# A change to a kernel

A Trainium2 kernel in raw Bass. Each change is traced through the code before it is run; then its result is given, and at the end why.

## The inputs

From the reference program:

~~~python
kernel_name = 'mk_conv_attn_hybrid_d4_conv_nchw512_r4_86b449'
~~~

The reference program's inputs, by name, type and shape:

~~~text
x: float32 [16, 128, 32, 32]
L0_conv_conv_w: float32 [128, 8, 3, 3]
L0_conv_bn1_gamma: float32 [128]
L0_conv_bn1_beta: float32 [128]
L0_conv_bn2_gamma: float32 [128]
L0_conv_bn2_beta: float32 [128]
L0_conv_prelu_a: float32 [128]
L1_conv_w_qkv: float32 [384, 128]
L1_conv_w_dw: float32 [384, 1, 5, 5]
L1_conv_w_pw: float32 [48, 8, 8]
L1_conv_w_proj: float32 [128, 256]
L1_conv_bn_gamma: float32 [128]
L1_conv_bn_beta: float32 [128]
L2_attn_wq_s: float32 [128, 128]
L2_attn_wk_s: float32 [128, 128]
L2_attn_wv_r: float32 [128, 32]
L2_attn_wq_r: float32 [128, 128]
L2_attn_wk_ret: float32 [16, 16]
L2_attn_w_out: float32 [128, 128]
L2_ffn_router_w: float32 [11, 128]
L2_ffn_W1: float32 [6, 128, 341]
L2_ffn_b1: float32 [6, 341]
L2_ffn_W2: float32 [6, 341, 128]
L2_ffn_b2: float32 [6, 128]
L3_attn_Wq: float32 [128, 4096]
L3_attn_bq: float32 [4096]
L3_attn_Wk: float32 [128, 1024]
L3_attn_bk: float32 [1024]
L3_attn_Wv: float32 [128, 1024]
L3_attn_bv: float32 [1024]
L3_attn_Wo: float32 [1024, 128]
L3_attn_bo: float32 [128]
L3_ffn_gate_w: float32 [1, 128, 8]
L3_ffn_experts: float32 [8, 128, 128]
~~~

## The kernel

This version passes the check below. Parts that the changes do not touch are left out, as marked.

~~~python
from contextlib import ExitStack
import concourse.bass as bass
from concourse import mybir
F32 = mybir.dt.float32
BF16 = mybir.dt.bfloat16
ALU = mybir.AluOpType
ACT = mybir.ActivationFunctionType
AX = mybir.AxisListType
C = 128
B = 16
HW = 32
N = HW * HW
T = B * N
CH = 512
NCH = T // CH
EPS = 1e-5
class Chain:
    def __init__(self, eng, sem, base=0):
        self.eng, self.sem, self.base, self.n = eng, sem, base, 0
    def __call__(self, ins):
        self.n += 1
        ins.then_inc(self.sem, 1)
        self.eng.wait_ge(self.sem, self.base + self.n)
# ... lines 24 to 33 left out
    def sb(self, name, shape, dt=F32):
        return self.ctx.enter_context(self.nc.sbuf_tensor(f"{self.tag}_{name}", shape, dt))
    def ps(self, name, shape, dt=F32):
        return self.ctx.enter_context(self.nc.psum_tensor(f"{self.tag}_{name}", shape, dt))
    def sem(self, name):
        self.sems.append(self.nc.alloc_semaphore(f"{self.tag}_{name}"))
        return self.sems[-1]
# ... lines 41 to 54 left out
        s = m.sem("step")
# ... lines 56 to 79 left out
        Y = m.sb("Y", [C, T])
# ... lines 81 to 96 left out
        vec = m.sem("vec")
        act = m.sem("act")
        pe_s = m.sem("pe")
# ... lines 100 to 306 left out
SIDE = 36
# ... lines 308 to 310 left out
NF = len(PLACES)
# ... lines 312 to 315 left out
MARGIN = 1
# ... lines 317 to 326 left out
        for t, (py, px) in enumerate(PATTERN):
# ... lines 328 to 336 left out
def wait_if(eng, sem, value):
    if not isinstance(value, int) or value > 0:
        eng.wait_ge(sem, value)
# ... lines 340 to 360 left out
def phase_linatt(nc, K, D, X):
    with Mem(nc, "la") as m:
# ... lines 363 to 396 left out
        pool, vec = m.sem("pool"), m.sem("vec")
        const_ready, pad_zero, wagg_ready = m.sem("const_ready"), m.sem("pad_zero"), m.sem("wagg_ready")
# ... lines 399 to 408 left out
        def window(u, p, dy, dx, rows=HW):
# ... lines 410 to 428 left out
        with nc.Block() as block:
# ... lines 430 to 609 left out
            def _(v):
# ... lines 611 to 613 left out
                step(v.tensor_tensor(wpq[:, :], pwt[:, 0, :, :].rearrange("p j c -> p (j c)"), K["mask8"][:, :], ALU.mult))
# ... lines 615 to 625 left out
                    step(v.tensor_copy(densel[:, s, 16 * s:16 * s + 16], K["mask8"][:, 0:C:HD]))
# ... lines 627 to 633 left out
                        v.tensor_tensor(num_w[w][:, :], vkp[step[1]][:, 0:C], K["mask8"][:, :], ALU.mult)
# ... lines 635 to 666 left out
                def batch(b, u, last):
                    first = isinstance(b, int) and b == 0
# ... lines 669 to 682 left out
            def _(a):
# ... lines 684 to 696 left out
                def chunk(b, c, last):
                    a.wait_ge(acc_ready, acc_aggregate(b, last) + c + 1)
                    part, h = c // 2, c % 2
# ... lines 700 to 746 left out
def phase_linatt_norm(nc, K, D, X):
    with Mem(nc, "lan") as m:
# ... lines 749 to 752 left out
        S, T0, V = (cv[:, i:i + 1] for i in range(3))
# ... lines 754 to 756 left out
        pool, vec = m.sem("pool"), m.sem("vec")
        W = 2 * N
        NT = T // W
# ... lines 760 to 801 left out
def over(eng, total, step, r=2, peel=1):
# ... lines 803 to 812 left out
    def __init__(self, m, K, X, r=2):
        self.K, self.X, self.r = K, X, r
# ... lines 815 to 882 left out
def phase_attn_prep(nc, K, D, X):
    R = 4
    with Mem(nc, "ap") as m:
# ... lines 886 to 891 left out
        part = [m.sb(f"part{w}", [C, 2, 3, CH], BF16) for w in range(R)]
# ... lines 893 to 896 left out
        pw = m.ps("pw", [C, C])
        w_in, pool, m_ready, w_ready, wu_mm = (m.sem(x) for x in ("w_in", "pool", "m_ready", "w_ready", "wu_mm"))
        vec = m.sem("vec")
        z_ready, uv_ready, high, left1, mid, low = (m.sem(x) for x in ("z_ready", "uv_ready", "high", "left1", "mid", "low"))
# ... lines 901 to 903 left out
        with nc.Block() as block:
# ... lines 905 to 930 left out
                def step(n, w, last):
                    ln.gpsimd(g, n, w % 2)
                    if not isinstance(n, int) or n > 1:
                        lows(n - 2, (w - 2) % R)
# ... lines 935 to 938 left out
            def _(pe):
# ... lines 940 to 943 left out
                def step(n, u, last):
                    ln.tensor_back(pe, n, u)
                    if ahead(n):
                        ln.tensor_front(pe, n + 2, u)
                    pe.wait_ge(ln.saved, n + 1)
                    for z, w in enumerate((wq, wk)):
                        wait_if(pe, left1, 2 * n - 1 + z)
                        pe.matmul(pz[z][:, :], w[:, :], xc[u][:, :], start=True, stop=True).then_inc(z_ready, 1)
                    for h in range(2):
                        wait_if(pe, uv_saved, 2 * n - 1 + h)
                        for r in range(2):
                            k = 2 * h + r
                            done = pe.matmul(puv[h][:, r, :], xc[u][:, k * C:(k + 1) * C], wuv[:, :], start=True, stop=True)
                        done.then_inc(uv_ready, 1)
# ... lines 958 to 969 left out
                def step(n, w, last):
                    u = w % 2
                    wait_if(v, uv_ready, 2 * n - 2)
                    ln.vector_save(v, n, xc[u][:, :])
                    if not isinstance(n, int) or n > 0:
                        results(n - 1, (w - 1) % R)
                    if ahead(n):
                        ln.vector_stats(v, n + 2, u)
# ... lines 978 to 993 left out
                def step(n, w, last):
                    if not isinstance(n, int) or n > 0:
                        mids(n - 1, (w - 1) % R)
                    if not last:
                        ln.scalar(a, n + 1, (w + 1) % 2)
                    if ahead(n, 3):
                        ln.sync(a, n + 3, (w + 1) % 2)
                    for z in range(2):
                        a.wait_ge(z_ready, 2 * n + z + 1)
                        wait_if(a, z_out[w], 16 // R * (n - w))
                        a.activation(part[w][:, z, 0, :], pz[z][:, :], ACT.Copy, scale=SCALE if z == 0 else 1.0).then_inc(high, 1)
# ... lines 1005 to 1050 left out
def phase_attn(nc, K, D, X):
# ... lines 1052 to 1056 left out
    with Mem(nc, "at") as m:
# ... lines 1058 to 1075 left out
        S = [m.ps(f"S{u}", [C, CH]) for u in range(RING)]
        num = m.ps("num", [C, CH])
        den = m.ps("den", [C, CH])
        w_in, const_ready = m.sem("w_in"), m.sem("const_ready")
# ... lines 1080 to 1097 left out
        def side_at(b, what, last=False):
# ... lines 1099 to 1110 left out
        def side_free(b, at):
# ... lines 1112 to 1115 left out
            before = SIDE0 if is_first(b) else SIDE3 if tail else SIDE1 if isinstance(b, int) and b == 1 else SIDE2
# ... lines 1117 to 1121 left out
        with nc.Block() as block:
            @block.sync
            def _(sp):
# ... lines 1125 to 1131 left out
                def rows(b, u, z):
# ... lines 1133 to 1147 left out
                def slot(b, u, last):
# ... lines 1149 to 1170 left out
            def _(g):
                for u in range(2):
                    g.memset(ko[u][KQ:KM, :, :], 1.0).then_inc(const_ready, 1)
                def pair(b, i):
# ... lines 1175 to 1178 left out
                def retrieve(b, h, part, tokens):
                    done = (0, 1, 4, 7, 7, 9, 10)[part]
# ... lines 1181 to 1215 left out
                def slot(b, u, last):
# ... lines 1217 to 1230 left out
            def _(pe):
                pe.wait_ge(w_in, 16)
                pe.wait_ge(const_ready, 2)
                def fill(w, b, u, free, bank):
# ... lines 1235 to 1294 left out
                def slot(b, u, last):
                    first = is_first(b)
                    at = 0
# ... lines 1298 to 1319 left out
            def _(v):
# ... lines 1321 to 1366 left out
                def slot(b, u, last):
                    first = is_first(b)
                    at = 0
# ... lines 1370 to 1383 left out
            def _(a):
# ... lines 1385 to 1409 left out
                def slot(b, u, last):
                    first = is_first(b)
# ... lines 1412 to 1429 left out
def phase_norm(nc, K, X, Y, tag, tokens=None):
    with Mem(nc, tag) as m:
        R = 4
# ... lines 1433 to 1443 left out
                def step(n, u, last):
                    if tokens is None:
                        ln.scalar(a, n, u)
                        return
                    wait_if(a, tok_out[u], 16 // R * (n - u))
                    ln.scalar(a, n, u)
                    a.wait_ge(ln.xt_ready, n + 1)
                    a.dma_start(tokens[bass.ds(n * CH, CH), :].rearrange("(r p) c -> p r c", p=C), ln.xt[u][:, :, :])\
                     .then_inc(tok_out[u], 16)
# ... lines 1453 to 1458 left out
                def step(n, u, last):
                    ln.tensor_back(pe, n, u)
                    if ahead(n, R):
                        ln.tensor_front(pe, n + R, u)
# ... lines 1463 to 1467 left out
                def step(n, u, last):
                    ln.vector_save(v, n, Y[:, bass.ds(n * CH, CH)])
                    if ahead(n, R):
                        ln.vector_stats(v, n + R, u)
# ... lines 1472 to 1484 left out
        for j, part in enumerate(parts):
            w[i, j] = part / 6
    return w
def phase_router(nc, K, D, Y, wcol, b2w):
    with Mem(nc, "rt") as m:
# ... lines 1490 to 1506 left out
        w_in, vec, pe_s, act, rev_ready = (m.sem(x) for x in ("w_in", "vec", "pe", "act", "rev_ready"))
        mean_ready, max_ready, wt_ready, w11_ready, ew_ready = (
            m.sem(x) for x in ("mean_ready", "max_ready", "wt_ready", "w11_ready", "ew_ready"))
        NM, SUM, V1, V2, R1, S = (cv[:, i:i + 1] for i in range(6))
        with nc.Block() as block:
# ... lines 1512 to 1516 left out
            def _(g):
                g.iota(rev[:, :], pattern=[[-1, NP11]], base=NP11, channel_multiplier=0,
                       allow_small_or_imprecise_dtypes=True).then_inc(rev_ready, 1)
            @block.tensor
            def _(pe):
                pe.wait_ge(w_in, 64)
                pe.wait_ge(mean_ready, 1)
                pe.matmul(pl[:, :], mean[:, :], rw[:, :], start=True, stop=True).then_inc(pe_s, 1)
                pe.wait_ge(w11_ready, 1)
                pe.transpose(pt[:, :], t1[:, :], K["ident"][0:B, 0:B]).then_inc(pe_s, 1)
# ... lines 1527 to 1529 left out
                pe.matmul(p6[:, :], pw6[:, :], wT[:, :], start=True, stop=True).then_inc(pe_s, 1)
                pe.wait_ge(ew_ready, 1)
                pe.matmul(pb[:, :], b2[:, :], ew[:, :], start=True, stop=True).then_inc(pe_s, 1)
            @block.scalar
            def _(a):
                a.wait_ge(max_ready, 1)
                a.activation(p[:, :], pl[:, :], ACT.Exp, bias=NM, accum_out=SUM).then_inc(act, 1)
            @block.vector
            def _(v):
# ... lines 1539 to 1544 left out
                v.wait_ge(pe_s, 1)
# ... lines 1546 to 1564 left out
                v.wait_ge(pe_s, 2)
                step(v.tensor_copy(wT[:, :], pt[:, :]))
                v.sem_inc(wt_ready, 1)
                v.wait_ge(pe_s, 3)
# ... lines 1569 to 1573 left out
                v.wait_ge(pe_s, 4)
                step(v.tensor_copy(b2w[:, :], pb[:, :]))
def phase_ffn(nc, K, D, X, Y, wcol, b2w):
    R = 4
    LEAD = 2
    with Mem(nc, "ff") as m:
# ... lines 1580 to 1589 left out
        with nc.Block() as block:
# ... lines 1591 to 1596 left out
            def _(pe):
# ... lines 1598 to 1603 left out
                def batch(b, u, last):
                    pe.wait_ge(w2_ready, b + 1)
                    for j in range(ITEMS):
# ... lines 1607 to 1614 left out
                        done = pe.matmul(po[half][:, :], w2s[u][:, f, :], hs[j % R][:, :],
# ... lines 1616 to 1630 left out
            def _(v):
                v.wait_ge(w_in, 48)
                def scale(b, u):
                    wait_if(v, h_used, ITEMS * (b - 1))
                    v.tensor_tensor(w2s[u][:, :, :], w2[:, :, :],
                                    wcol[:, :, bass.ds(b, 1)].to_broadcast([C, FT, C]), ALU.mult).then_inc(w2_ready, 1)
# ... lines 1637 to 1648 left out
def phase_gqa(nc, K, D, X, Y):
    GH = G8 * H4
    TL = N // C
    with Mem(nc, "gq") as m:
# ... lines 1653 to 1678 left out
        w_in, vec, prep_mm, xs_ready, ks_ready, prep_done = (m.sem(x) for x in ("w_in", "vec", "prep_mm", "xs_ready", "ks_ready", "prep_done"))
# ... lines 1680 to 1685 left out
        with nc.Block() as block:
            @block.sync
            def _(sp):
                for dst, src in ((wk, "Wk"), (wqT, "WqT"), (wvT, "WvT"), (wo, "Wo")):
                    sp.dma_start(dst[:, :, :], D[src]).then_inc(w_in, 16)
                for dst, src in ((bkT, "bkT"), (bvT, "bvT"), (bqT, "bqT"), (bo, "bo")):
                    sp.dma_start(dst[:, :], D[src]).then_inc(w_in, 16)
                def step(b, u, last):
                    wait_if(sp, s_mm, b - 1)
                    sp.dma_start(ys[u][:, :], Y[:, bass.ds(b * N, N)]).then_inc(y_in[u], 16)
                over(sp, B, step)
            @block.tensor
            def _(pe):
# ... lines 1699 to 1714 left out
                pe.matmul(pc[:, :], K["ones"][:, :], bk_[:, :, :].rearrange("p i b -> p (i b)"), start=True, stop=True).then_inc(prep_mm, 1)
# ... lines 1716 to 1723 left out
                def sums(b):
                    pe.wait_ge(w_ready, b + 1)
                    pe.matmul(pws[:, :, :], K["ones"][:, :], sc[:, :, :], start=True, stop=True).then_inc(ws_mm, 1)
# ... lines 1727 to 1729 left out
                def step(b, u, last):
                    if not isinstance(b, int) or b + 2 < B:
                        scores(b + 2, u)
                    pe.wait_ge(a_ready, b + 1)
                    for h in range(2):
                        wait_if(pe, x_ready, 2 * b - 1 + h)
                        pe.matmul(po[h][:, :], A[u][:, :], Y[:, bass.ds(b * N + h * CH, CH)], start=True, stop=True).then_inc(o_mm, 1)
                    if not last:
                        sums(b + 1)
# ... lines 1739 to 1745 left out
            def _(v):
# ... lines 1747 to 1773 left out
                def below_max(b, st):
# ... lines 1775 to 1779 left out
                    st(v.reduce_max(red[:, :], scv, AX.X))
                    v.tensor_tensor(scv, scv, red[:, :].rearrange("p (t o) -> p t o", o=1).to_broadcast([C, TL * H4, G8]),
                                    ALU.subtract).then_inc(sub_ready2, 1)
                def weights(b, st):
                    v.wait_ge(e_ready, b + 1)
                    st(v.reduce_sum(red[:, :], scv, AX.X))
                    st(v.reciprocal(red[:, :], red[:, :]))
                    v.tensor_tensor(scv, scv, red[:, :].rearrange("p (t o) -> p t o", o=1).to_broadcast([C, TL * H4, G8]),
                                    ALU.mult).then_inc(w_ready, 1)
                def mixing(b, u, st):
                    v.wait_ge(ws_mm, b + 1)
                    st(v.reduce_sum(wsum[:, :], pws[:, :, :].rearrange("p t (h g) -> p g (t h)", g=G8), AX.X))
                    st(v.tensor_tensor(mix[:, :, :], vo[:, :, :], wsum[:, :].rearrange("p (g o) -> p g o", o=1).to_broadcast([C, G8, C]), ALU.mult))
                    st(v.tensor_mul(bt[:, :], bvo[:, :], wsum[:, :]))
                    wait_if(v, o_mm, 2 * b - 2)
                    st(v.reduce_sum(A[u][:, :], mix[:, :, :].rearrange("p g n -> p n g"), AX.X))
                    st(v.reduce_sum(bias[u][:, :], bt[:, :], AX.X))
                    st(v.tensor_add(bias[u][:, :], bias[u][:, :], bo[:, :]))
                    v.sem_inc(a_ready, 1)
                st = Chain(v, dstep)
                below_max(0, st)
                weights(0, st)
                FIRST = st.n
                def step(b, u, last):
                    st = Chain(v, dstep, NW * b + FIRST)
                    if not last:
                        below_max(b + 1, st)
                    mixing(b, u, st)
                    if not last:
                        weights(b + 1, st)
                        assert st.n == NW
                    for h in range(2):
                        v.wait_ge(o_mm, 2 * b + h + 1)
                        xb = X[:, bass.ds(b * N + h * CH, CH)]
                        v.scalar_tensor_tensor(xb, po[h][:, :], bias[u][:, :], xb, ALU.add, ALU.add).then_inc(x_ready, 1)
                over(v, B, step)
E8 = 8
ITERS = 8
TOP = N // E8
NT = T // C
# ... lines 1820 to 1882 stand in the diff
                                 zeros[:, :, :]).then_inc(zero_out, 16)
                sp.wait_ge(zero_out, 16 * (NT // 16))
# ... lines 1885 to 1979 stand in the diff
                step(v.tensor_tensor(cg[:, :, :], tmp[:, :, :], bc_t(uu[:, :]), ALU.mult))
                step(v.tensor_tensor(tmp[:, :, :], bc_t(ss[:, :]), tmp[:, :, :], ALU.subtract))
                step(v.tensor_tensor(tmp[:, :, :], tmp[:, :, :], bc_t(uu[:, :]), ALU.mult))
                step(v.tensor_scalar(tmp[:, :, :], tmp[:, :, :], -1.0, 1.0, ALU.mult, ALU.add))
# ... lines 1984 to 2059 stand in the diff
        ew = m.sb("ew", [C, E8, C])
        got = m.sb("got", [C, E8, C])
        gotT = m.sb("gotT", [C, E8, C])
        give = m.sb("give", [C, E8, C])
        rows = [m.sb(f"rows{u}", [C, TI, C]) for u in range(4)]
        pt = [m.ps(f"pt{u}", [C, C]) for u in range(2)]
        po = [m.ps(f"po{u}", [C, C]) for u in range(2)]
        px = [[m.ps(f"px{u}{h}", [C, 4, C]) for h in range(2)] for u in range(2)]
        e_in, got_in = m.sem("e_in"), m.sem("got_in")
        t_ready, t_saved, o_mm, o_saved, added = (m.sem(x) for x in ("t_ready", "t_saved", "o_mm", "o_saved", "added"))
        rows_in = [m.sem(f"rows_in{u}") for u in range(4)]
        out = [m.sem("out0"), m.sem("out1")]
        x_mm, x_ready = m.sem("x_mm"), m.sem("x_ready")
        with nc.Block() as block:
            @block.gpsimd
            def _(g):
                for e in range(E8):
                    g.indirect_dma_start(got[:, e, :], None, D["tokens"], bass.IndirectOffsetOnAxis(ap=ids[:, e:e + 1], axis=0))\
                     .then_inc(got_in, 16)
                for e in range(E8):
                    g.wait_ge(o_saved, e + 1)
                    if e:
                        g.wait_ge(added, 16 * e)
                    g.indirect_dma_start(D["res"], bass.IndirectOffsetOnAxis(ap=places[:, e:e + 1], axis=0), give[:, e, :], None,
                                         compute_op=ALU.add).then_inc(added, 16)
            @block.sync
            def _(sp):
                sp.dma_start(ew[:, :, :], D["experts"]).then_inc(e_in, 16)
                sp.wait_ge(added, 16 * E8)
                def step(b, u, last):
                    wait_if(sp, x_mm, 2 * b - 6)
                    sp.dma_start(rows[u][:, :, :], D["res"].rearrange("(p t) c -> p t c", p=C)[:, bass.ds(b * TI, TI), :])\
                      .then_inc(rows_in[u], 16)
                over(sp, B, step, 4)
            @block.tensor
            def _(pe):
                for e in range(E8):
                    pe.wait_ge(got_in, 16 * E8)
                    wait_if(pe, t_saved, e - 1)
                    pe.transpose(pt[e % 2][:, :], got[:, e, :], K["ident"][:, :]).then_inc(t_ready, 1)
# ... lines 2100 to 2104 left out
                def step(b, u, last):
                    pe.wait_ge(rows_in[u], 4 * (b - u) + 16)
                    for h in range(2):
                        wait_if(pe, x_ready, 2 * b + h - 3)
                        for r in range(4):
                            done = pe.transpose(px[u % 2][h][:, r, :], rows[u][:, 4 * h + r, :], K["ident"][:, :])
                        done.then_inc(x_mm, 1)
                over(pe, B, step, 4)
            @block.vector
            def _(v):
# ... lines 2115 to 2117 left out
                for e in range(E8):
                    v.wait_ge(o_mm, e + 1)
                    v.tensor_scalar(give[:, e, :], po[e % 2][:, :], ws[:, e:e + 1], None, ALU.mult).then_inc(o_saved, 1)
                def step(b, u, last):
                    for h in range(2):
                        v.wait_ge(x_mm, 2 * b + h + 1)
                        xb = X[:, bass.ds(b * N + h * CH, CH)]
                        v.tensor_tensor(xb, xb, px[u][h][:, :, :].rearrange("p r c -> p (r c)"), ALU.add).then_inc(x_ready, 1)
                over(v, B, step)
            @block.scalar
            def _(a):
                def step(b, u, last):
                    a.wait_ge(x_ready, 2 * b + 2)
                    a.dma_start(D["out"][bass.ds(b, 1)].rearrange("o c n -> c (o n)"), X[:, bass.ds(b * N, N)]).then_inc(out[u], 16)
# ... lines 2132 to 2134 left out
def build(nc, D):
    with ExitStack() as ctx:
        def sb(name, shape, dt=F32):
            return ctx.enter_context(nc.sbuf_tensor(name, shape, dt))
        K = {"ident": sb("ident", [C, C]), "ones": sb("ones", [C, C]),
             "neghalf": sb("neghalf", [C, C]), "mask8": sb("mask8", [C, C]),
             "eps": sb("eps", [C, 4]), "negone": sb("negone", [C, 4]),
             "stats": sb("bnstats", [C, NCH, 6])}
        X = sb("X", [C, T])
# ... lines 2144 to 2154 left out
        with Mem(nc, "ffn") as m:
            Y = m.sb("Y", [C, T])
# ... lines 2157 to 2160 left out
        with Mem(nc, "gqa") as m:
            Y = m.sb("Y", [C, T])
            phase_norm(nc, K, X, Y, "n3")
            phase_gqa(nc, K, D, X, Y)
        with Mem(nc, "moe") as m:
            Y = m.sb("Y", [C, T])
            ids, places = (m.sb(x, [C, E8], mybir.dt.int32) for x in ("ids", "places"))
            ws = m.sb("ws", [C, E8])
# ... lines 2169 to 2216 left out
    arrays, D = {}, {}
    for name, a in data.items():
        arrays[f"in_{name}_dram"] = a
        D[name] = nc.dram_tensor(f"in_{name}_dram", a.shape, mybir.dt.from_np(a.dtype), kind="ExternalInput").ap()
# ... lines 2221 to 2224 left out
~~~

## The check

Each version is built for the chip and then run in the instruction-level simulator with its race detector on. The run must end, and the outputs must be finite and agree with the reference within bounds. A version can fail by a data race, a semaphore race, a deadlock, NaN or inf, wrong values, a read of memory that it has not written, or a refusal by the build. The simulator fills memory that was never written with NaN and refuses most reads of bytes that still belong to an earlier tile.

## Change 1, to the kernel above

~~~diff
--- before.py
+++ after.py
@@ -1820,63 +1820,78 @@
 CLIP = 1e-10
 def phase_route(nc, K, D, Y, ids, places, ws):
     with Mem(nc, "sk") as m:
-        gw = m.sb("gw", [C, 4, C])
+        gw = m.sb("gw", [C, 32])
         gT = [m.sb(f"gT{u}", [C, CH]) for u in range(2)]
         G = m.sb("G", [C, NT, E8])
+        GE = m.sb("GE", [C, E8, NT])
         tmp = m.sb("tmp", [C, NT, E8])
+        tmpE = m.sb("tmpE", [C, E8, NT])
         cg = m.sb("cg", [C, NT, E8])
-        mask = m.sb("mask", [C, NT, E8], BF16)
-        oneb = m.sb("oneb", [C, C], BF16)
-        lower = m.sb("lower", [C, C], BF16)
         uu = m.sb("uu", [C, NT])
         ss = m.sb("ss", [C, NT])
         vv = m.sb("vv", [C, E8])
         part = m.sb("part", [C, E8])
-        thr = m.sb("thr", [C, E8], mybir.dt.int32)
-        cand = m.sb("cand", [C, E8], mybir.dt.int32)
-        bit = m.sb("bit", [C, E8], mybir.dt.int32)
-        cnt = m.sb("cnt", [C, E8])
-        need = m.sb("need", [C, E8])
-        tot = m.sb("tot", [C, NT, E8])
-        cum = m.sb("cum", [C, E8, NT])
-        zero = m.sb("zero", [C, NT])
-        slot, token = m.sb("slot", [C, 1]), m.sb("token", [C, C])
-        before = m.sb("before", [C, E8, NT])
-        onehot = m.sb("onehot", [C, E8, NT])
-        upto = m.sb("upto", [C, E8, NT])
-        wE = m.sb("wE", [C, E8, NT])
-        onehotT = m.sb("onehotT", [C, E8, C])
-        rows = m.sb("rows", [C, E8, 2, C])
-        tile_of, base, rank, tok = (m.sb(x, [C, E8]) for x in ("tile_of", "base", "rank", "tok"))
-        sel = m.sb("sel", [C, E8, C])
         zeros = m.sb("zeros", [C, 16, C])
-        pcn = m.ps("pcn", [C, 16, E8])
-        pp = [m.ps(f"pp{h}", [C, 64, E8]) for h in range(2)]
-        pq = [m.ps(f"pq{h}", [C, 64, E8]) for h in range(2)]
-        pw = [m.ps(f"pw{h}", [C, 64, E8]) for h in range(2)]
-        pr = m.ps("pr", [C, E8])
+        cgK = m.sb("cgK", [C, E8, 16, E8])
+        cgL = m.sb("cgL", [C, N])
+        emask = m.sb("emask", [C, E8])
+        same_e = m.sb("same_e", [C, C])
+        earlier = m.sb("earlier", [C, C])
+        token_sum = m.sb("token_sum", [C, C], BF16)
+        chunk = m.sb("chunk", [C, C])
+        ext = m.sb("ext", [C, 2], BF16)
+        slot, slots = m.sb("slot", [C, 1]), m.sb("slots", [C, C])
+        place = m.sb("place", [C, N])
+        cand = m.sb("cand", [C, 1], mybir.dt.int32)
+        miss = m.sb("miss", [C, 1], mybir.dt.int32)
+        count = m.sb("count", [C, 1])
+        ties = m.sb("ties", [C, 1])
+        need, need_here, first, end = (m.sb(x, [C, 1]) for x in ("need", "need_here", "first", "end"))
+        junk = m.sb("junk", [C, N], BF16)
+        chosen = m.sb("chosen", [C, N])
+        tie = m.sb("tie", [C, N])
+        rank = m.sb("rank", [C, N])
+        chosen_b, rank_b, code_b = (m.sb(x, [C, N], BF16) for x in ("chosen_b", "rank_b", "code_b"))
+        here = m.sb("here", [C, C])
+        onehot = m.sb("onehot", [C, E8, C], BF16)
+        where = m.sb("where", [C, E8, 2])
+        local, pos, code, wden = (m.sb(x, [C, E8]) for x in ("local", "pos", "code", "wden"))
+        low = m.sb("low", [C, E8], mybir.dt.int32)
+        high = m.sb("high", [C, E8], mybir.dt.int32)
+        fr = [m.ps(f"fr{u}", [C, 2, CH]) for u in range(2)]
+        fw = [m.ps(f"fw{u}", [C, 2, CH]) for u in range(2)]
+        pp = [fr[0][:, u, :] for u in range(2)]
+        pq = [fr[1][:, u, :] for u in range(2)]
+        pr = fw[0][:, 0, 0:E8]
+        cgT = fw[1]
+        pcn = fw[0][:, 1, :]
         g_in, const_ready, pool = m.sem("g_in"), m.sem("const_ready"), m.sem("pool")
         g_copied, g_tp = m.sem("g_copied"), m.sem("g_tp")
-        g_mm, g_saved, vec, pe_s, v_ready = (m.sem(x) for x in ("g_mm", "g_saved", "vec", "pe", "v_ready"))
+        g_mm, g_saved, vec = (m.sem(x) for x in ("g_mm", "g_saved", "vec"))
+        sum_mm, part_ready = m.sem("sum_mm"), m.sem("part_ready")
         zero_out = m.sem("zero_out")
+        masks_ready = m.sem("masks_ready")
+        cgK_ready, cgT_ready, cgL_ready = (m.sem(x) for x in ("cgK_ready", "cgT_ready", "cgL_ready"))
         bisect_mm, bisect_vec = m.sem("bisect_mm"), m.sem("bisect_vec")
+        ties_ready, first_ties, chosen_ready, chosen_copied, token_mm = (
+            m.sem(x) for x in ("ties_ready", "first_ties", "chosen_ready", "chosen_copied", "token_mm"))
+        rank_ready, rank_copied, first_slots, code_ready = (
+            m.sem(x) for x in ("rank_ready", "rank_copied", "first_slots", "code_ready"))
+        onehot_ready, where_mm, where_read, found_mm, found_read = (
+            m.sem(x) for x in ("onehot_ready", "where_mm", "where_read", "found_mm", "found_read"))
         def bc_e(v8):
             return v8.rearrange("p (o e) -> p o e", o=1).to_broadcast([C, NT, E8])
         def bc_t(v):
             return v.rearrange("p (t o) -> p t o", o=1).to_broadcast([C, NT, E8])
-        found = (*pp, *pq)
-        def flat(bank):
-            return bank[:, :, :].rearrange("p t e -> p (t e)")
-        def bc_n(v8):
-            return v8.rearrange("p (e o) -> p e o", o=1).to_broadcast([C, v8.shape[-1], C])
+        def flat(pair):
+            return pair[:, :, :].rearrange("p h n -> p (h n)")
         BITS = 30
         NG4 = NCH // 4
         with nc.Block() as block:
             @block.sync
             def _(sp):
                 sp.wait_ge(const_ready, 1)
-                for j in range(4):
-                    sp.dma_start(gw[:, j, 32 * j:32 * j + E8], D["gate_w"]).then_inc(g_in, 16)
+                sp.dma_start(gw[:, 0:E8], D["gate_w"]).then_inc(g_in, 16)
                 sp.wait_ge(const_ready, 2)
                 for k in range(NT // 16):
                     sp.dma_start(D["res"].rearrange("(p t) c -> p t c", p=C)[:, 16 * k:16 * k + 16, :],
@@ -1885,95 +1900,117 @@
             @block.gpsimd
             def _(g):
                 step = Chain(g, pool)
-                step(g.memset(gw[:, :, :], 0.0))
+                step(g.memset(gw[:, :], 0.0))
                 g.sem_inc(const_ready, 1)
-                step(g.memset(oneb[:, :], 1.0))
-                step(g.memset(lower[:, :], 1.0))
-                step(g.memset(zero[:, :], 0.0))
                 step(g.memset(zeros[:, :, :], 0.0))
                 step(g.iota(slot[:, :], pattern=[[0, 1]], base=0, channel_multiplier=1, allow_small_or_imprecise_dtypes=True))
-                step(g.iota(token[:, :], pattern=[[1, C]], base=0, channel_multiplier=0, allow_small_or_imprecise_dtypes=True))
-                step(g.affine_select(out=lower[:, :], in_=lower[:, :], pattern=[[1, C]], base=-1,
-                                     channel_multiplier=-1, compare_op=ALU.is_ge, fill=0.0))
+                step(g.iota(slots[:, :], pattern=[[1, C]], base=0, channel_multiplier=0, allow_small_or_imprecise_dtypes=True))
+                step(g.iota(chunk[:, :], pattern=[[1, 16], [0, E8]], base=0, channel_multiplier=0, allow_small_or_imprecise_dtypes=True))
+                step(g.iota(place[:, :], pattern=[[1, N]], base=0, channel_multiplier=0, allow_small_or_imprecise_dtypes=True))
                 g.sem_inc(const_ready, 1)
+                g.wait_ge(masks_ready, 1)
+                g.affine_select(out=earlier[:, :], in_=same_e[:, :], pattern=[[1, C]], base=-1,
+                                channel_multiplier=-1, compare_op=ALU.is_ge, fill=0.0).then_inc(masks_ready, 1)
             @block.tensor
             def _(pe):
-                pe.wait_ge(g_in, 64)
-                pe.wait_ge(const_ready, 2)
+                pe.wait_ge(g_in, 16)
                 def step(n, u, last):
                     wait_if(pe, g_copied, n - 1)
                     for j in range(4):
-                        done = pe.matmul(pp[u][:, :, :].rearrange("p t e -> p (t e)"), gw[:, j, :],
-                                         Y[:, bass.ds((4 * n + j) * CH, CH)], start=(j == 0), stop=(j == 3))
+                        done = pe.matmul(pp[u][32 * j:32 * j + 32, :], gw[:, :],
+                                         Y[:, bass.ds((4 * n + j) * CH, CH)], start=True, stop=True)
                     done.then_inc(g_mm, 1)
                     if not isinstance(n, int) or n:
                         tokens(n - 1, 1 - u)
                 def tokens(n, u):
                     pe.wait_ge(g_copied, n + 1)
-                    wait_if(pe, g_saved, n - 1)
+                    wait_if(pe, g_saved, 2 * n - 2)
                     for k in range(4):
-                        done = pe.transpose(pq[u][:, :, :].rearrange("p t e -> p (t e)")[:, k * C:(k + 1) * C],
+                        done = pe.transpose(pq[u][:, k * C:(k + 1) * C],
                                             gT[u][:, k * C:(k + 1) * C], K["ident"][:, :])
                     done.then_inc(g_tp, 1)
                 over(pe, NG4, step, 2, 2)
                 tokens(NG4 - 1, 1)
                 for i in range(ITERS):
-                    pe.wait_ge(v_ready, i + 1)
-                    pe.matmul(pr[:, :], K["ones"][:, :], part[:, :], start=True, stop=True).then_inc(pe_s, 1)
+                    pe.wait_ge(part_ready, i + 1)
+                    pe.matmul(pr, K["ones"][:, :], part[:, :], start=True, stop=True).then_inc(sum_mm, 1)
+                pe.wait_ge(cgK_ready, 1)
+                for k in range(E8):
+                    h, at = k // 4, slice((k % 4) * C, (k % 4 + 1) * C)
+                    done = pe.transpose(cgT[:, h, at], cgK[:, k, :, :].rearrange("p s e -> p (s e)"), K["ident"][:, :])
+                    if k % 4 == 3:
+                        done.then_inc(cgT_ready, 1)
+                pe.wait_ge(masks_ready, 2)
                 with pe.Fori(0, BITS + 1) as i:
                     pe.wait_ge(bisect_vec, i + 1)
-                    for c in range(8):
-                        last = pe.matmul(pcn[:, :, :], oneb[:, :], mask[:, 16 * c:16 * c + 16, :], start=(c == 0), stop=(c == 7))
-                    last.then_inc(bisect_mm, 1)
-                pe.wait_ge(v_ready, ITERS + 1)
+                    pe.matmul(pcn[:, 0:1], same_e[:, :], count[:, :], start=True, stop=True).then_inc(bisect_mm, 1)
+                pe.wait_ge(ties_ready, 1)
+                pe.matmul(pcn[:, 1:2], earlier[:, :], ties[:, :], start=True, stop=True).then_inc(first_ties, 1)
+                pe.wait_ge(chosen_copied, 1)
                 for h in range(2):
-                    pe.matmul(pp[h][:, :, :], lower[:, :], mask[:, 64 * h:64 * h + 64, :], start=True, stop=True)
-                    last = pe.matmul(pq[h][:, :, :], oneb[:, :], mask[:, 64 * h:64 * h + 64, :], start=True, stop=True)
-                last.then_inc(pe_s, 1)
-                pe.wait_ge(v_ready, ITERS + 2)
-                for h in range(2):
-                    pe.matmul(pp[h][:, :, :], lower[:, :], mask[:, 64 * h:64 * h + 64, :], start=True, stop=True)
-                    last = pe.matmul(pq[h][:, :, :], oneb[:, :], mask[:, 64 * h:64 * h + 64, :], start=True, stop=True)
-                last.then_inc(pe_s, 1)
-                pe.wait_ge(v_ready, ITERS + 3)
+                    done = pe.matmul(fr[0][:, h, :], token_sum[:, :], chosen_b[:, h * CH:(h + 1) * CH], start=True, stop=True)
+                done.then_inc(token_mm, 1)
+                pe.wait_ge(rank_ready, 1)
+                pe.matmul(pcn[:, 2:3], earlier[:, :], rank[:, N - 1:N], start=True, stop=True).then_inc(first_slots, 1)
+                pe.wait_ge(onehot_ready, 1)
                 for e in range(E8):
-                    h, at = e // 4, slice((e % 4) * C, (e % 4 + 1) * C)
-                    for bank, source in ((pp, onehot), (pq, upto), (pw, wE)):
-                        last = pe.transpose(flat(bank[h])[:, at], source[:, e, :], K["ident"][:, :])
-                last.then_inc(pe_s, 1)
-                pe.wait_ge(v_ready, ITERS + 4)
+                    done = pe.matmul(cgT[:, 0, 2 * e:2 * e + 2], onehot[:, e, :], ext[:, :], start=True, stop=True)
+                done.then_inc(where_mm, 1)
+                pe.wait_ge(rank_copied, 1)
+                pe.wait_ge(code_ready, 1)
                 for e in range(E8):
-                    last = pe.matmul(flat(found[e // 2])[:, (e % 2) * 2 * C:(e % 2 + 1) * 2 * C], onehotT[:, e, :],
-                                     rows[:, e, :, :], start=True, stop=True)
-                last.then_inc(pe_s, 1)
+                    if e == 1:
+                        pe.wait_ge(where_read, 1)
+                    if e >= 2:
+                        pe.wait_ge(found_read, e - 1)
+                    for bank, row in ((fr[e % 2], rank_b), (fw[e % 2], code_b)):
+                        for h in range(2):
+                            done = pe.matmul(bank[:, h, :], onehot[:, e, :], row[:, h * CH:(h + 1) * CH], start=True, stop=True)
+                    done.then_inc(found_mm, 1)
             @block.scalar
             def _(a):
                 def step(n, u, last):
                     a.wait_ge(g_mm, n + 1)
                     wait_if(a, g_tp, n - 1)
-                    a.copy(gT[u][:, :], pp[u][:, :, :].rearrange("p t e -> p (t e)")).then_inc(g_copied, 1)
+                    a.copy(gT[u][:, :], pp[u]).then_inc(g_copied, 1)
                 over(a, NG4, step)
+                a.wait_ge(cgT_ready, 2)
+                a.copy(cgL[:, CH:N], cgT[:, 1, :]).then_inc(cgL_ready, 1)
+                a.wait_ge(chosen_ready, 1)
+                a.copy(chosen_b[:, :], chosen[:, :]).then_inc(chosen_copied, 1)
+                a.wait_ge(rank_ready, 1)
+                a.copy(rank_b[:, :], rank[:, :]).then_inc(rank_copied, 1)
             @block.vector
             def _(v):
+                step = Chain(v, vec)
+                step(v.reduce_sum(emask[:, :], K["ident"][:, :].rearrange("p (s e) -> p e s", e=E8), AX.X))
+                v.tensor_copy(same_e[:, :].rearrange("p (s e) -> p s e", e=E8),
+                              emask[:, :].rearrange("p (o e) -> p o e", o=1).to_broadcast([C, 16, E8])).then_inc(masks_ready, 1)
+                step(v.tensor_copy(token_sum[:, :], K["mask8"][:, :]))
+                v.wait_ge(const_ready, 2)
+                step(v.tensor_tensor(chunk[:, :], chunk[:, :], K["mask8"][:, :], ALU.mult))
+                step(v.reduce_sum(first[:, :], chunk[:, :], AX.X))
+                step(v.tensor_scalar(ext[:, 0:1], first[:, :], 1.0 / E8, None, ALU.mult))
                 def save(n, u, last):
                     v.wait_ge(g_tp, n + 1)
+                    gates = pq[u].rearrange("p (k j x) -> p j k x", j=4, x=32)[:, :, :, 0:E8]
                     v.tensor_scalar(G[:, bass.ds(16 * n, 16), :].rearrange("p (j k) e -> p j k e", k=4),
-                                    pq[u][:, :, :].rearrange("p t e -> p (t e)")
-                                    .rearrange("p (k j x) -> p j k x", j=4, x=32)[:, :, :, 0:E8],
-                                    CLIP, None, ALU.max).then_inc(g_saved, 1)
+                                    gates, CLIP, None, ALU.max).then_inc(g_saved, 1)
+                    for_e = pq[u].rearrange("p (k j x) -> p x j k", j=4, x=32)[:, 0:E8, :, :]
+                    v.tensor_scalar(GE[:, :, bass.ds(16 * n, 16)].rearrange("p e (j k) -> p e j k", k=4),
+                                    for_e, CLIP, None, ALU.max).then_inc(g_saved, 1)
                 over(v, NG4, save)
-                v.wait_ge(g_saved, NG4)
-                step = Chain(v, vec)
-                gt = G[:, :, :].rearrange("p t e -> p e t")
+                v.wait_ge(g_saved, 2 * NG4)
                 for i in range(ITERS):
                     if i == 0:
-                        step(v.reduce_sum(part[:, :], gt, AX.X))
+                        step(v.reduce_sum(part[:, :], GE[:, :, :], AX.X))
                     else:
-                        step(v.tensor_tensor(tmp[:, :, :], G[:, :, :], bc_t(uu[:, :]), ALU.mult))
-                        step(v.reduce_sum(part[:, :], tmp[:, :, :].rearrange("p t e -> p e t"), AX.X))
-                    v.sem_inc(v_ready, 1)
-                    v.wait_ge(pe_s, i + 1)
-                    step(v.reciprocal(vv[:, :], pr[:, :]))
+                        step(v.tensor_tensor(tmpE[:, :, :], GE[:, :, :],
+                                             uu[:, :].rearrange("p (o t) -> p o t", o=1).to_broadcast([C, E8, NT]), ALU.mult))
+                        step(v.reduce_sum(part[:, :], tmpE[:, :, :], AX.X))
+                    v.sem_inc(part_ready, 1)
+                    v.wait_ge(sum_mm, i + 1)
+                    step(v.reciprocal(vv[:, :], pr))
                     step(v.tensor_tensor(tmp[:, :, :], G[:, :, :], bc_e(vv[:, :]), ALU.mult))
                     step(v.reduce_sum(ss[:, :], tmp[:, :, :], AX.X))
                     step(v.reciprocal(uu[:, :], ss[:, :]))
@@ -1984,76 +2021,65 @@
                 step(v.tensor_tensor(tmp[:, :, :], tmp[:, :, :], cg[:, :, :], ALU.subtract))
                 step(v.scalar_tensor_tensor(tmp[:, :, :].rearrange("p t e -> p (t e)"), cg[:, :, :].rearrange("p t e -> p (t e)"), 0.5,
                                             tmp[:, :, :].rearrange("p t e -> p (t e)"), ALU.is_gt, ALU.mult))
-                step(v.tensor_tensor(cg[:, :, :], cg[:, :, :], tmp[:, :, :], ALU.add))
-                step(v.memset(thr[:, :], 0))
+                v.tensor_tensor(cgK[:, :, :, :].rearrange("p k s e -> p s k e"), cg[:, :, :].rearrange("p (s k) e -> p s k e", k=E8),
+                                tmp[:, :, :].rearrange("p (s k) e -> p s k e", k=E8), ALU.add).then_inc(cgK_ready, 1)
+                step(v.memset(cand[:, :], 1 << (BITS - 1)))
+                v.wait_ge(cgT_ready, 1)
+                step(v.tensor_copy(cgL[:, 0:CH], cgT[:, 0, :]))
+                v.wait_ge(cgL_ready, 1)
                 for i in range(BITS):
-                    step(v.tensor_single_scalar(cand[:, :], thr[:, :], 1 << (BITS - 1 - i), ALU.bitwise_or))
-                    v.tensor_tensor(mask[:, :, :], cg[:, :, :], bc_e(cand[:, :].bitcast(F32)), ALU.is_ge).then_inc(bisect_vec, 1)
+                    bit = 1 << (BITS - 1 - i)
+                    v.tensor_scalar(junk[:, :], cgL[:, :], cand[:, :].bitcast(F32), None, ALU.is_ge, ALU.add,
+                                    accum_out=count[:, :]).then_inc(bisect_vec, 1)
                     v.wait_ge(bisect_mm, i + 1)
-                    step(v.reduce_sum(cnt[:, :], pcn[:, :, :].rearrange("p t e -> p e t"), AX.X))
-                    step(v.tensor_scalar(bit[:, :], cnt[:, :], float(TOP), float(1 << (BITS - 1 - i)), ALU.is_ge, ALU.mult))
-                    step(v.tensor_tensor(thr[:, :], thr[:, :], bit[:, :], ALU.bitwise_or))
-                thf = thr[:, :].bitcast(F32)
-                v.tensor_tensor(mask[:, :, :], cg[:, :, :], bc_e(thf), ALU.is_gt).then_inc(bisect_vec, 1)
+                    step(v.tensor_scalar(miss[:, :], pcn[:, 0:1], float(TOP), float(bit), ALU.is_lt, ALU.mult))
+                    step(v.tensor_tensor(cand[:, :], cand[:, :], miss[:, :], ALU.bitwise_xor))
+                    if bit > 1:
+                        step(v.tensor_single_scalar(cand[:, :], cand[:, :], bit >> 1, ALU.bitwise_or))
+                thr = cand[:, :].bitcast(F32)
+                v.tensor_scalar(chosen[:, :], cgL[:, :], thr, None, ALU.is_gt, ALU.add, accum_out=count[:, :]).then_inc(bisect_vec, 1)
+                v.tensor_scalar(tie[:, :], cgL[:, :], thr, None, ALU.is_equal, ALU.add, accum_out=ties[:, :]).then_inc(ties_ready, 1)
+                v.wait_ge(ties_ready, 1)
+                zero_row = zeros[:, :, :].rearrange("p t c -> p (t c)")[:, 0:N]
+                step(v.tensor_tensor_scan(rank[:, :], tie[:, :], zero_row, 0.0, ALU.add, ALU.add))
                 v.wait_ge(bisect_mm, BITS + 1)
-                step(v.reduce_sum(cnt[:, :], pcn[:, :, :].rearrange("p t e -> p e t"), AX.X))
-                step(v.tensor_scalar(need[:, :], cnt[:, :], -1.0, float(TOP), ALU.mult, ALU.add))
-                step(v.tensor_copy(G[:, :, :], mask[:, :, :]))
-                step(v.tensor_tensor(mask[:, :, :], cg[:, :, :], bc_e(thf), ALU.is_equal))
-                v.sem_inc(v_ready, 1)
-                v.wait_ge(pe_s, ITERS + 1)
-                for h in range(2):
-                    step(v.tensor_copy(tot[:, 64 * h:64 * h + 64, :], pq[h][:, :, :]))
+                step(v.tensor_scalar(need[:, :], pcn[:, 0:1], -1.0, float(TOP), ALU.mult, ALU.add))
+                v.wait_ge(first_ties, 1)
+                step(v.tensor_tensor(need_here[:, :], need[:, :], pcn[:, 1:2], ALU.subtract))
+                step(v.scalar_tensor_tensor(tie[:, :], rank[:, :], need_here[:, :], tie[:, :], ALU.is_le, ALU.mult))
+                v.tensor_tensor(chosen[:, :], chosen[:, :], tie[:, :], ALU.add).then_inc(chosen_ready, 1)
+                v.wait_ge(chosen_ready, 1)
+                v.tensor_tensor_scan(rank[:, :], chosen[:, :], zero_row, 0.0, ALU.add, ALU.add).then_inc(rank_ready, 1)
+                v.wait_ge(token_mm, 1)
+                v.scalar_tensor_tensor(code_b[:, :], cgL[:, :], 0.5, flat(fr[0]), ALU.is_gt, ALU.mult).then_inc(code_ready, 1)
+                v.wait_ge(rank_ready, 1)
+                v.wait_ge(first_slots, 1)
+                step(v.tensor_copy(first[:, :], pcn[:, 2:3]))
+                step(v.tensor_copy(ext[:, 1:2], first[:, :]))
+                step(v.tensor_tensor(end[:, :], first[:, :], rank[:, N - 1:N], ALU.add))
+                step(v.tensor_scalar(here[:, :], slots[:, :], first[:, :], None, ALU.is_ge))
+                step(v.scalar_tensor_tensor(here[:, :], slots[:, :], end[:, :], here[:, :], ALU.is_lt, ALU.mult))
+                v.tensor_tensor(onehot[:, :, :], here[:, :].rearrange("p (o n) -> p o n", o=1).to_broadcast([C, E8, C]),
+                                emask[:, :].rearrange("p (e o) -> p e o", o=1).to_broadcast([C, E8, C]), ALU.mult)\
+                 .then_inc(onehot_ready, 1)
+                v.wait_ge(where_mm, 1)
+                v.tensor_copy(where[:, :, :], cgT[:, 0, 0:2 * E8].rearrange("p (e z) -> p e z", z=2)).then_inc(where_read, 1)
+                v.wait_ge(where_read, 1)
+                step(v.tensor_scalar(local[:, :], where[:, :, 1], -1.0, slot[:, :], ALU.mult, ALU.add))
                 for e in range(E8):
-                    step(v.tensor_tensor_scan(cum[:, e, :], tot[:, :, e], zero[:, :], 0.0, ALU.add, ALU.add))
-                for h in range(2):
-                    step(v.tensor_tensor(tot[:, 64 * h:64 * h + 64, :], pp[h][:, :, :], tot[:, 64 * h:64 * h + 64, :], ALU.subtract))
-                step(v.tensor_tensor(tot[:, :, :], tot[:, :, :], cum[:, :, :].rearrange("p e t -> p t e"), ALU.add))
-                step(v.tensor_tensor(tot[:, :, :], tot[:, :, :], bc_e(need[:, :]), ALU.is_lt))
-                step(v.tensor_tensor(tot[:, :, :], tot[:, :, :], mask[:, :, :], ALU.mult))
-                step(v.tensor_tensor(G[:, :, :], G[:, :, :], tot[:, :, :], ALU.add))
-                step(v.reduce_sum(uu[:, :], G[:, :, :], AX.X))
-                step(v.tensor_scalar(uu[:, :], uu[:, :], 1.0, None, ALU.add))
-                step(v.reciprocal(uu[:, :], uu[:, :]))
-                step(v.scalar_tensor_tensor(tmp[:, :, :].rearrange("p t e -> p (t e)"), cg[:, :, :].rearrange("p t e -> p (t e)"), 0.5,
-                                            G[:, :, :].rearrange("p t e -> p (t e)"), ALU.is_gt, ALU.mult))
-                step(v.tensor_tensor(wE[:, :, :].rearrange("p e t -> p t e"), tmp[:, :, :], bc_t(uu[:, :]), ALU.mult))
-                step(v.tensor_copy(mask[:, :, :], G[:, :, :]))
-                v.sem_inc(v_ready, 1)
-                v.wait_ge(pe_s, ITERS + 2)
-                for h in range(2):
-                    tiles = slice(64 * h, 64 * h + 64)
-                    step(v.tensor_copy(tot[:, tiles, :], pq[h][:, :, :]))
-                    step(v.tensor_tensor(upto[:, :, tiles], pp[h][:, :, :].rearrange("p t e -> p e t"),
-                                         mask[:, tiles, :].rearrange("p t e -> p e t"), ALU.add))
-                for e in range(E8):
-                    step(v.tensor_tensor_scan(cum[:, e, :], tot[:, :, e], zero[:, :], 0.0, ALU.add, ALU.add))
-                step(v.tensor_scalar(before[:, :, :], cum[:, :, :], slot[:, :], None, ALU.is_le))
-                step(v.tensor_tensor(onehot[:, :, 1:NT], before[:, :, 0:NT - 1], before[:, :, 1:NT], ALU.subtract))
-                step(v.tensor_scalar(onehot[:, :, 0:1], before[:, :, 0:1], -1.0, 1.0, ALU.mult, ALU.add))
-                v.sem_inc(v_ready, 1)
-                step(v.reduce_sum(tile_of[:, :], before[:, :, :], AX.X))
-                step(v.tensor_tensor(before[:, :, :], before[:, :, :], tot[:, :, :].rearrange("p t e -> p e t"), ALU.mult))
-                step(v.reduce_sum(base[:, :], before[:, :, :], AX.X))
-                step(v.tensor_scalar(rank[:, :], base[:, :], -1.0, slot[:, :], ALU.mult, ALU.add))
-                v.wait_ge(pe_s, ITERS + 3)
-                for h in range(2):
-                    four = slice(4 * h, 4 * h + 4)
-                    for dst, bank in ((onehotT[:, four, :], pp), (rows[:, four, 0, :], pq), (rows[:, four, 1, :], pw)):
-                        step(v.tensor_copy(dst, flat(bank[h]).rearrange("p (k n) -> p k n", n=C)))
-                v.sem_inc(v_ready, 1)
-                v.wait_ge(pe_s, ITERS + 4)
-                pair = [flat(found[k]).rearrange("p (e z n) -> p e z n", z=2, n=C) for k in range(4)]
-                for k in range(4):
-                    step(v.tensor_tensor(sel[:, 2 * k:2 * k + 2, :], pair[k][:, :, 0, :], bc_n(rank[:, 2 * k:2 * k + 2]), ALU.is_le))
-                step(v.reduce_sum(tok[:, :], sel[:, :, :], AX.X))
-                step(v.scalar_tensor_tensor(ids[:, :], tile_of[:, :], float(C), tok[:, :], ALU.mult, ALU.add))
-                step(v.scalar_tensor_tensor(places[:, :], tok[:, :], float(NT), tile_of[:, :], ALU.mult, ALU.add))
-                step(v.tensor_tensor(sel[:, :, :], token[:, :].rearrange("p (o n) -> p o n", o=1).to_broadcast([C, E8, C]),
-                                     bc_n(tok[:, :]), ALU.is_equal))
-                for k in range(4):
-                    step(v.tensor_tensor(sel[:, 2 * k:2 * k + 2, :], sel[:, 2 * k:2 * k + 2, :], pair[k][:, :, 1, :], ALU.mult))
-                step(v.reduce_sum(ws[:, :], sel[:, :, :], AX.X))
+                    v.wait_ge(found_mm, e + 1)
+                    step(v.tensor_scalar(junk[:, :], flat(fr[e % 2]), local[:, e:e + 1], None, ALU.is_le, ALU.add,
+                                         accum_out=pos[:, e:e + 1]))
+                    v.scalar_tensor_tensor(junk[:, :], place[:, :], pos[:, e:e + 1], flat(fw[e % 2]), ALU.is_equal, ALU.mult,
+                                           accum_out=code[:, e:e + 1]).then_inc(found_read, 1)
+                step(v.scalar_tensor_tensor(ids[:, :], where[:, :, 0], float(N), pos[:, :], ALU.mult, ALU.add))
+                step(v.tensor_scalar(low[:, :], ids[:, :], C - 1, 7, ALU.bitwise_and, ALU.logical_shift_left))
+                step(v.tensor_single_scalar(high[:, :], ids[:, :], 7, ALU.logical_shift_right))
+                step(v.tensor_tensor(places[:, :], low[:, :], high[:, :], ALU.bitwise_or))
+                v.wait_ge(found_read, E8)
+                step(v.tensor_scalar(wden[:, :], code[:, :], 1.0, None, ALU.add))
+                step(v.reciprocal(wden[:, :], wden[:, :]))
+                step(v.scalar_tensor_tensor(ws[:, :], code[:, :], 0.5, wden[:, :], ALU.is_gt, ALU.mult))
 def phase_experts(nc, K, D, X, ids, places, ws):
     TI = N // C
     with Mem(nc, "ex") as m:
~~~

### Trace

1. Hunks, all in `phase_route`.
- Hunk 1: `gw` shrinks to [C,32]. New SBUF tiles `GE`, `tmpE`, `cgK`, `cgL`, `emask`, `same_e`, `earlier`, `token_sum`, `chunk`, `ext`, `place`, `junk`, `chosen`, `tie`, `rank` and bf16 copies. PSUM becomes `fr[0..1]`, `fw[0..1]`, with aliases `pp`, `pq`, `pr`, `cgT`, `pcn`. New semaphores. One `gate_w` DMA.
- Hunk 2: new iotas, `earlier`, gate matmuls into partition strips, new PE tail, three scalar copies, mask set-up, `g_saved` raised twice per trip.
- Hunk 3: bisection on `cgL`, tie handling, slot search, `ids`, `places`, `ws`.

2. PSUM. Each [C,2,512] fp32 tensor is 4 KiB, two banks, so four tensors fill all 8 banks. `pp[u]` is bank u of `fr[0]`, `pq[u]` bank u of `fr[1]`, `pr` bank 0 of `fw[0]`, `pcn` bank 1 of `fw[0]`, `cgT` is `fw[1]`.

3. SBUF per partition, in KiB. New tiles: gT 4; G, GE, tmp, tmpE, cg 20; uu, ss 1; zeros 8; cgK, cgL 8; five fp32 [C,C] tiles 2.5; token_sum 0.25; place 4; junk 2; chosen, tie, rank 12; three bf16 rows 6; onehot 2. About 70. The old set held gw 2, gT 4, G/tmp/cg 12, mask 2, tot/cum 8, before/onehot/upto/wE 16, onehotT 4, rows 8, sel 4, zeros 8, also about 70. No real growth.

4. Gate matmuls. `pp[u][32 * j:32 * j + 32, :]` starts at 0, 32, 64, 96 with M=32. The Trainium skill ("TensorE: Matmul & The Clock Gate") gives these four starts as column tile positions. Each writes its own quadrant with `start=True`, and all 128 partitions are written before `a.copy`. `gw` is memset, then `const_ready` 1, then the DMA, then `g_in` 16.

5. Gate loop counts. The matmul of trip n waits `g_copied` n-1, the copy of n-2 in the same slot. `tokens(n)` waits `g_saved` 2n-2: n=2 needs 2 (both saves of trip 0), n=7 needs 12 (saves of trips 0..5). The final `g_saved` 16 equals 2·NG4. Closed by `wait_if(pe, g_saved, 2 * n - 2)`.

6. Masks. `emask[p,e]` = (p%8==e), chained. `same_e` raises `masks_ready` to 1, gpsimd waits 1 and raises it to 2, PE waits 2. The removed PE wait on `const_ready` 2 covered `oneb` and `lower`, both gone. Vector waits `const_ready` 2 before `chunk`, `zeros`, `slot`, `slots`, `place`.

7. Layout. `cgK[p,k,s,e]` is tile t=8s+k. The transposes give `cgL[(s,e), k*128+p]`, token s*1024+local. `ids` = s*N+pos. `places` = (id&127)<<7 | id>>7 = p*128+t, which matches `"(p t) c"`. Vector reads `cgT` bank 0 after `cgT_ready` 1 while PE writes bank 1; scalar reads bank 1 after 2.

8. What is `mask8`? The lines that build it are left out, and `HD` too. `token_sum` needs groups of 8 partitions (p//8); with them `chunk` sums to 8s and `1.0 / E8` gives s. Not decided by the printed lines.

9. Bisection. Trip i: the count raises `bisect_vec` to i+1, PE writes `pcn[:, 0:1]`, vector waits `bisect_mm` i+1. The next PE write needs the next count, issued after the chained read of `pcn`. For i=0, `cand`=2^29, a miss clears the bit by xor, then bit 28 is set. For i=29 no new bit is set. `junk` writes are separated by these waits.

10. Ties: does PE write the `pcn` bank while vector reads it? Vector raises `bisect_vec` 31 and `ties_ready` 1, waits for the latter and runs the scan. It then waits `bisect_mm` 31 only and reads `pcn[:, 0:1]` in `step(v.tensor_scalar(need...`. PE, after `pe.wait_ge(ties_ready, 1)`, writes `pcn[:, 1:2]`, same bank, all four quadrants. Vector's `v.wait_ge(first_ties, 1)` comes after the `need` read, and PE waits on nothing that follows that read. So the write and the read are unordered. The bytes differ, column 1 against column 0. The Trainium skill ("PSUM — Partial Sum Buffer") says a different address in the same bank × quadrant still collides, and that guarding goes by bank. In time, the small matmul likely ends during the 1024-element scan, so actual overlap is improbable, but no semaphore orders the pair.

11. Later `pcn` use. `pcn[:, 2:3]` is written after `rank_ready`, which follows the chained `need_here` read, and it is read after `first_slots`. Ordered. `fr[0]` token sums wait `chosen_copied`; `code_b` waits `token_mm`. `chosen` from the `is_gt` op is read after `ties_ready`, raised by the next vector op.

12. `where` matmuls write `cgT[:, 0, 0:16]` after `onehot_ready`, long after both `cgL` copies. Operands are bf16 on both sides. `ext[:, 1:2]` holds `first` ≤128, s ≤15, `rank_b` ≤128, `code_b` ≤8, all exact in bf16. `ext` writes are chained before `onehot`.

13. Found loop. e=0 overwrites `fr[0]` after `code_ready` (its last reader) and `fw[0]`, whose `pcn` read precedes `onehot_ready`. e=1 overwrites `fw[1]` after `where_read`. e=2 waits `found_read` 1, e=7 waits 6. Vector reads `fr/fw[e%2]` after `found_mm` e+1. The PSUM side holds.

14. Neighbours on vector in that loop. The second op, `v.scalar_tensor_tensor(junk[:, :], place...)`, carries `.then_inc(found_read, 1)` and is not chained. The next trip waits `found_mm` e+2, then writes `junk[:, :]` again. Does that wait imply the earlier write finished? For e=0: `found_mm` 2 needs only `where_read`, not `found_read` 1. For e=3: `found_mm` 5 needs `found_read` 3, trip 2's op, not trip 3's. So consecutive writes of all `junk` bytes have no semaphore between them, on trips 0→1 through 6→7. They share an in-order queue; the Trainium skill measures a same-engine read-after-write as unsafe and does not say the same of write-after-write. The values are never read.

15. Tail. `pos` is chained, `code` is read after `found_read` 8, and `ids` feeds chained integer ops. Weight: code c>0 gives 1/(c+1), the same as the old `uu` times mask. Each op takes at most one PSUM tensor input. No deadlock: every wait value traced above is reached.

16. Weighing. Counts, first writes and layout close, subject to the unseen `mask8`. Two unordered pairs remain: the PE write of `pcn[:, 1:2]` against the vector read of `pcn[:, 0:1]` in one bank, met first, and the repeated `junk` write. Both exist on every schedule as missing order, though whether either is flagged depends on the detector counting disjoint bytes of a bank or same-engine writes. The forecast is a data race, most likely in the `pcn` bank at the `need` read.

Verdict before the run: it fails with a data race (chance of passing: 36 in 100).

### Result

The version failed with a data race.

~~~text
PsumBankConflict: PSUM bank conflict (core 0): DVE READ(sk_fw0) and the earlier PE WRITE(sk_fw0) both use PSUM bank 5, partitions 0-31, and nothing orders them: the earlier instruction is PE instruction #14720 and engine DVE is only synchronized with PE instructions through #14719.
Prior Instruction I-23922 :  PE Matmult wait:S[sk_ties_ready]>=1 out=[dt.float32@sk_fw0_set+513:[[1024, 128], [1, 1]]] in=[dt.float32@sk_ties_set:[[1, 128], [1, 1]], dt.float32@sk_earlier_set:[[128, 128], [1, 128]]] start_tensor_calc=True stop_tensor_calc=True tile_size=(128, 128) tile_position=(0, 0)  update:S[sk_first_ties]++1
Current Instruction I-24460 : DVE TensorScalarPtr wait:S[sk_bisect_mm]>=31 out=[dt.float32@sk_need_set:[[1, 128], [1, 1]]] in=[dt.float32@sk_fw0_set+512:[[1024, 128], [1, 1]], -1, 128] op0=AluOpType.mult reverse0=False op1=AluOpType.add reverse1=False apply_transpose=False is_tensor_scalar_addr=False is_scalar_tensor_tensor=False is_tensor_tensor_scan=False negate_second_output=False  update:S[sk_vec]++1
~~~

## Trying a fix

Step 10 found it: the prior write is `pcn[:, 1:2]` (PE #14720, `sk_fw0` offset 513), the current read is `need` from offset 512, bank 5, ordered only through #14719. Waiting for `first_ties` before `need` orders them. Step 14's repeated `junk` writes get a wait too.

~~~diff
--- before.py
+++ after.py
@@ -2044,6 +2044,6 @@
                 step(v.tensor_tensor_scan(rank[:, :], tie[:, :], zero_row, 0.0, ALU.add, ALU.add))
                 v.wait_ge(bisect_mm, BITS + 1)
+                v.wait_ge(first_ties, 1)
                 step(v.tensor_scalar(need[:, :], pcn[:, 0:1], -1.0, float(TOP), ALU.mult, ALU.add))
-                v.wait_ge(first_ties, 1)
                 step(v.tensor_tensor(need_here[:, :], need[:, :], pcn[:, 1:2], ALU.subtract))
                 step(v.scalar_tensor_tensor(tie[:, :], rank[:, :], need_here[:, :], tie[:, :], ALU.is_le, ALU.mult))
@@ -2073,4 +2073,5 @@
                     v.scalar_tensor_tensor(junk[:, :], place[:, :], pos[:, e:e + 1], flat(fw[e % 2]), ALU.is_equal, ALU.mult,
                                            accum_out=code[:, e:e + 1]).then_inc(found_read, 1)
+                    v.wait_ge(found_read, e + 1)
                 step(v.scalar_tensor_tensor(ids[:, :], where[:, :, 0], float(N), pos[:, :], ALU.mult, ALU.add))
                 step(v.tensor_scalar(low[:, :], ids[:, :], C - 1, 7, ALU.bitwise_and, ALU.logical_shift_left))
~~~

Both `pcn` reads now follow the `first_ties` matmul, whose `start=True` leaves column 0 data intact, and the next write follows `rank_ready`. PE needs only `ties_ready` for it, so no deadlock. The added `found_read` waits count 1 to 8 and order the `junk` writes. Space is unchanged. What remains is the left-out `mask8` and values after this point, which the first run did not reach. Chance of passing: 82 in 100.

The patched version passed the check.

The pass confirms that waiting for `first_ties` before the `need` read closes the fault; the patched version was not run on a chip. That wait is a cure that keeps the packed columns and gives up only the overlap of that read with the ties matmul. Sending that matmul to another bank would also do. The `found_read` wait in the loop was not tested alone, so the run does not show that it was needed.

## Why change 1 failed

The deciding rule is in the message and in the Trainium skill ("PSUM — Partial Sum Buffer"): two engines on one bank × quadrant must be ordered, even on disjoint columns. Before the change, `need` came from a chained read of `pcn` that ended before vector raised `v_ready`, and the matmuls released by it wrote `pp` and `pq`, never `pcn`.

A chip is exposed too: by the skill, an overlap raises `PSUM_COLLISION` and colliding readers mostly get wrong data. The scan in between likely makes overlap rare (not run).

The trace in hindsight. Step 10 decided it: it named the pair that the message prints. The result settles one doubt of step 16: the detector does count disjoint bytes of one bank. The second unordered pair, the repeated `junk` write of step 14, got its own wait in the patched version, and the failing run stopped earlier, so whether it would be flagged is not settled here. Steps 8 and 15 rested on the left-out `mask8` lines; the patched version passed with them as they are.

To carry over. When several small matmul results are packed into columns of one PSUM bank, check each read by another engine against every PE write to the same bank and quadrants that can be in flight, not only the write of the column read. The reader's wait must cover the neighbouring matmul, or that matmul must wait for the read or write to another bank or to other quadrants.
